# Ordering of the window-table matmuls against the per-node score pass on the tensor engine, and a marker semaphore in the layer-norm statistics

A Trainium2 kernel in raw Bass, reviewed for correctness before it was run.

## The reference

~~~python
import numpy as np
import jax
import jax.numpy as jnp
def _softmax(x, axis=-1):
    return jax.nn.softmax(x, axis=axis)
def _gelu(x):
    return jax.nn.gelu(x, approximate=True)
def _silu(x):
    return jax.nn.silu(x)
def _sigmoid(x):
    return jax.nn.sigmoid(x)
def _layernorm(x, axis=-1, eps=1e-05):
    m = jnp.mean(x, axis=axis, keepdims=True)
    v = jnp.var(x, axis=axis, keepdims=True)
    return (x - m) / jnp.sqrt(v + eps)
def _scatter_add(tgt, idx, src, axis=0):
    return tgt.at[idx].add(src)
def _segment_sum(src, seg, n):
    return jax.ops.segment_sum(src, seg, n)
kernel_name = 'mk_gnn_resnorm_d2_gnn_r8_69204c'
def setup_inputs(seed: int=0):
    np.random.seed(seed)
    _w = jnp.asarray
    def _rec_inputs():
        import jax
        import jax.numpy as jnp
        _gk = jax.random.key(seed)
        x = -0.0001006 + 1 * jax.random.normal(jax.random.fold_in(_gk, 1), (6250, 96), jnp.float32)
        src = jax.random.randint(jax.random.fold_in(_gk, 2), (200000,), 0, 6250, jnp.int32)
        dst = jnp.minimum((6250 * jax.random.uniform(jax.random.fold_in(_gk, 3), (200000,)) ** 2.0).astype(jnp.int32), 49999)
        _o = jnp.argsort(dst, stable=True)
        src = src[_o]
        dst = dst[_o]
        edge_attr_96 = -4.21973e-06 + 0.0999841 * jax.random.normal(jax.random.fold_in(_gk, 12), (200000, 96), jnp.float32)
        return (x, src, dst, edge_attr_96)
    x, src, dst, edge_attr_96 = _rec_inputs()
    def _L0_gnn_setup():
        import jax, jax.numpy as jnp
        import numpy as np
        N_NODES = 6250
        N_EDGES = 100000
        D_IN = 96
        D_OUT = 96
        NEG_SLOPE = 0.2
        key = jax.random.key(seed)
        k1, k2, k3, k4, k5 = jax.random.split(key, 5)
        x = jax.random.normal(k1, (N_NODES, D_IN), dtype=jnp.float32)
        W = jax.random.normal(k2, (D_IN, D_OUT), dtype=jnp.float32) * (1.0 / np.sqrt(D_IN))
        att_src = jax.random.normal(k3, (D_OUT,), dtype=jnp.float32) * 0.1
        att_dst = jax.random.normal(k4, (D_OUT,), dtype=jnp.float32) * 0.1
        bias = jnp.zeros((D_OUT,), dtype=jnp.float32)
        edge_index = jax.random.randint(k5, (2, N_EDGES), 0, N_NODES, dtype=jnp.int64)
        return {'x': x, 'W': W, 'att_src': att_src, 'att_dst': att_dst, 'bias': bias, 'edge_index': edge_index}
    _L0_gnn_all = _L0_gnn_setup()
    _L0_gnn_in = {k: v for k, v in _L0_gnn_all.items() if k in ('W', 'att_src', 'att_dst', 'bias')}
    del _L0_gnn_all
    def _L1_gnn_setup():
        import jax, jax.numpy as jnp
        import numpy as np
        N_NODES = 6250
        N_EDGES = 100000
        HID = 96
        def _gelu(x):
            return jax.nn.gelu(x, approximate=False)
        key = jax.random.key(seed)
        ks = jax.random.split(key, 12)
        s = 1.0 / np.sqrt(HID)
        return {'x_feat': jax.random.normal(ks[0], (N_NODES, HID), jnp.float32), 'bases': jax.random.normal(ks[1], (N_EDGES, HID), jnp.float32) * 0.1, 'W_pre': jax.random.normal(ks[2], (HID, HID), jnp.float32) * s, 'b_pre': jax.random.normal(ks[3], (HID,), jnp.float32) * s, 'W1': jax.random.normal(ks[4], (HID, HID), jnp.float32) * s, 'b1': jax.random.normal(ks[5], (HID,), jnp.float32) * s, 'W2': jax.random.normal(ks[6], (HID, HID), jnp.float32) * s, 'b2': jax.random.normal(ks[7], (HID,), jnp.float32) * s, 'src': jax.random.randint(ks[8], (N_EDGES,), 0, N_NODES, jnp.int32), 'dst': jax.random.randint(ks[9], (N_EDGES,), 0, N_NODES, jnp.int32)}
    _L1_gnn_all = _L1_gnn_setup()
    _L1_gnn_in = {k: v for k, v in _L1_gnn_all.items() if k in ('W_pre', 'b_pre', 'W1', 'b1', 'W2', 'b2')}
    del _L1_gnn_all
    return {'x': x, 'src': src, 'dst': dst, 'edge_attr_96': edge_attr_96, 'L0_gnn_W': _L0_gnn_in['W'], 'L0_gnn_att_src': _L0_gnn_in['att_src'], 'L0_gnn_att_dst': _L0_gnn_in['att_dst'], 'L0_gnn_bias': _L0_gnn_in['bias'], 'L1_gnn_W_pre': _L1_gnn_in['W_pre'], 'L1_gnn_b_pre': _L1_gnn_in['b_pre'], 'L1_gnn_W1': _L1_gnn_in['W1'], 'L1_gnn_b1': _L1_gnn_in['b1'], 'L1_gnn_W2': _L1_gnn_in['W2'], 'L1_gnn_b2': _L1_gnn_in['b2']}
def reference(x, src, dst, edge_attr_96, L0_gnn_W, L0_gnn_att_src, L0_gnn_att_dst, L0_gnn_bias, L1_gnn_W_pre, L1_gnn_b_pre, L1_gnn_W1, L1_gnn_b1, L1_gnn_W2, L1_gnn_b2):
    import jax
    import jax.numpy as jnp
    def _L0_gnn_ref(x, W, att_src, att_dst, bias, edge_index):
        import jax, jax.numpy as jnp
        import numpy as np
        N_NODES = 6250
        N_EDGES = 100000
        D_IN = 96
        D_OUT = 96
        NEG_SLOPE = 0.2
        N = x.shape[0]
        h = x @ W
        loops = jnp.arange(N, dtype=edge_index.dtype)
        src = jnp.concatenate([edge_index[0], loops])
        dst = jnp.concatenate([edge_index[1], loops])
        a_src = h @ att_src
        a_dst = h @ att_dst
        e = jax.nn.leaky_relu(a_src[src] + a_dst[dst], NEG_SLOPE)
        m = jax.ops.segment_max(e, dst, num_segments=N)
        e = jnp.exp(e - m[dst])
        denom = jax.ops.segment_sum(e, dst, num_segments=N)
        alpha = e / (denom[dst] + 1e-16)
        out = jax.ops.segment_sum(h[src] * alpha[:, None], dst, num_segments=N)
        return jnp.tanh(out + bias)
    def _L1_gnn_ref(x_feat, bases, W_pre, b_pre, W1, b1, W2, b2, src, dst):
        import jax, jax.numpy as jnp
        import numpy as np
        N_NODES = 6250
        N_EDGES = 100000
        HID = 96
        def _gelu(x):
            return jax.nn.gelu(x, approximate=False)
        n = x_feat.shape[0]
        h = _gelu(x_feat @ W_pre + b_pre)
        msg = h[src] * bases
        aggr = jax.ops.segment_sum(msg, dst, num_segments=n)
        x = x_feat + aggr
        y = _gelu(_gelu(x @ W1 + b1) @ W2 + b2)
        return x + y
    edge_index = jnp.stack([src, dst])
    x = _layernorm(x + _L0_gnn_ref(x, L0_gnn_W, L0_gnn_att_src, L0_gnn_att_dst, L0_gnn_bias, edge_index), axis=-1)
    x = _layernorm(x + _L1_gnn_ref(x, edge_attr_96, L1_gnn_W_pre, L1_gnn_b_pre, L1_gnn_W1, L1_gnn_b1, L1_gnn_W2, L1_gnn_b2, src, dst), axis=-1)
    return x
_drawn_inputs = setup_inputs
def setup_inputs(seed=0):
    import zlib
    import numpy as np
    out = dict(_drawn_inputs(seed))
    spreads = {'L0_gnn_bias': (0.0, 0.1)}
    factors = {'L1_gnn_b_pre': 3.024}
    for name, (base, spread) in spreads.items():
        noise = np.random.default_rng([zlib.crc32(name.encode()), seed]).standard_normal(out[name].shape)
        drawn = base * np.exp(spread * noise) if base else spread * noise
        out[name] = jnp.asarray(drawn.astype(out[name].dtype))
    for name, factor in factors.items():
        out[name] = (out[name] * factor).astype(out[name].dtype)
    return out
~~~

## The kernel before

This version deadlocked:

~~~text
DeadlockException: Deadlock detected!
simulate(): machine quiescent with 13 timeline(s) still parked — deadlock:
  core 0 I-1460: parked on DeviceAcquire { device: Engine { engine: PE, component: WAIT_STAGE }, role: OTHER, parts: DeviceParts { mask: 65535, mode: 0 } }
  core 0 I-1460: parked on SemWait { wait: SyncWait { sync_type: semaphore, id: 127, ant_name: Some("a_peak"), wait_mode: sem_ge_reg, wait_value: None, wait_reg: Some("PE_tmp_1457") }, receive_overhead_ns: 29 }
  core 0 I-2669: parked on SemWait { wait: SyncWait { sync_type: semaphore, id: 111, ant_name: Some("s_line"), wait_mode: sem_ge_imm, wait_value: Some(1), wait_reg: None }, receive_overhead_ns: 7 }
  core 0 I-2671: parked on DeviceAcquire { device: Engine { engine: DVE, component: WAIT_STAGE }, role: OTHER, parts: DeviceParts { mask: 65535, mode: 0 } }
  core 0 I-2672: parked on DeviceAcquire { device: Engine { engine: DVE, component: WAIT_STAGE }, role: OTHER, parts: DeviceParts { mask: 65535, mode: 0 } }
  core 0 I-2674: parked on DeviceAcquire { device: Engine { engine: DVE, component: WAIT_STAGE }, role: OTHER, parts: DeviceParts { mask: 65535, mode: 0 } }
  core 0 I-2677: parked on DeviceAcquire { device: Engine { engine: DVE, component: WAIT_STAGE }, role: OTHER, parts: DeviceParts { mask: 65535, mode: 0 } }
[cut]
~~~

~~~python
from contextlib import ExitStack
import concourse.bass as bass
from concourse import mybir
FP32 = mybir.dt.float32
INT32 = mybir.dt.int32
ALU = mybir.AluOpType
ACT = mybir.ActivationFunctionType
AX = mybir.AxisListType
P = 128
TILES = 8
SLOTS = 5
RING = 3
WIN = 72
NEG = -1e30
SLOPE = 0.2
EPS = 1e-5
CB = 4
def gnn(nc, x, src, dst, edge_attr, w0, att_src, att_dst, bias0, w_pre, b_pre, w1, b1, w2, b2, out):
    N, D = x.shape
    E = src.shape[0]
    GE = P * TILES
    GROUPS = -(-E // GE)
    ROUNDS = (GROUPS - 1) // SLOTS
    LAST = GROUPS - 1
    LAST_P = (E - LAST * GE) // TILES
    assert LAST == ROUNDS * SLOTS and LAST_P * TILES == E - LAST * GE
    D1 = D + 1
    D2 = D + 2
    CN = CB * P
    CHUNKS = -(-N // CN)
    LAST_N = N - (CHUNKS - 1) * CN
    assert LAST_N <= P and CHUNKS % RING == 1
    FULL = N // P
    NP = CHUNKS * CN
    assert NP >= N + WIN
    TG = GROUPS // 2
    assert GROUPS == 2 * TG and TG <= P
    MAXW = -(-(N - 1) // WIN)
    ctx = ExitStack()
    with ctx:
        def sb(name, shape, dt=FP32):
            return ctx.enter_context(nc.sbuf_tensor(name, shape, dt))
        def sem(name):
            return ctx.enter_context(nc.semaphore(name))
        def sems(name, n):
            return [sem(f"{name}{i}") for i in range(n)]
        table0 = nc.dram_tensor("table0", (N, D2), FP32, kind="Internal").ap()
        table1 = nc.dram_tensor("table1", (N, D), FP32, kind="Internal").ap()
        iota = sb("iota", [P, NP], mybir.dt.int16)
        adst = sb("adst", [P, NP])
        peak = sb("peak", [P, NP])
        acc = sb("acc", [D1, NP])
        x1 = sb("x1", [P, NP // P, D])
        src_i = sb("src_i", [P, SLOTS, TILES], INT32)
        dst_i = sb("dst_i", [P, SLOTS, TILES], INT32)
        rows = sb("rows", [P, SLOTS, TILES * D2])
        attr = sb("attr", [P, SLOTS, TILES * D])
        onehot = sb("onehot", [P, SLOTS, TILES * WIN])
        other = sb("other", [P, TILES * WIN])
        score = sb("score", [P, TILES * WIN])
        weight = sb("weight", [P, TILES * WIN])
        top = sb("top", [P, WIN])
        top_col = sb("top_col", [WIN, 1])
        top_diag = sb("top_diag", [WIN, WIN])
        cand = sb("cand", [P, WIN])
        newp = sb("newp", [P, WIN])
        drop = sb("drop", [D1, WIN])
        fade = sb("fade", [D1, WIN])
        fade_x = sb("fade_x", [D1, WIN])
        onehot_x = sb("onehot_x", [P, TILES * WIN])
        ident = sb("ident", [P, P])
        ones = sb("ones", [P, P])
        zeros = sb("zeros", [P, P])
        w0x = sb("w0x", [D1, D2])
        w0t = sb("w0t", [D, D])
        att = sb("att", [D, 2])
        w0att = sb("w0att", [D, 2])
        w0dst = sb("w0dst", [D, P])
        w0both = sb("w0both", [D, P])
        turn_b = sb("turn_b", [D1, D1])
        w_prex = sb("w_prex", [D1, D])
        w1s = sb("w1s", [D, D])
        w2s = sb("w2s", [D, D])
        b1s = sb("b1s", [D, 1])
        b2s = sb("b2s", [D, 1])
        xs = sb("xs", [P, RING, CB * D])
        colw = sb("colw", [D1, RING, CN])
        colv = sb("colv", [D1, RING, CN])
        zcol = sb("zcol", [P, CN])
        rowt = sb("rowt", [P, RING, CB * D2])
        rowu = sb("rowu", [P, RING, CB * D])
        den = sb("den", [P, RING, CB])
        rden = sb("rden", [P, RING, CB])
        bst = sb("bst", [P, CB, 6])
        mv = sb("mv", [P, RING, 2 * CB])
        var = sb("var", [P, RING, CB])
        rstd = sb("rstd", [P, RING, CB])
        minus_half = sb("minus_half", [P, CB])
        dsts = attr[0:TG, :, :].rearrange("p s n -> p (s n)")[:, 0:2 * GE].bitcast(INT32)\
            .rearrange("p (k e) -> p k e", k=2)
        low = sb("low", [TG, 2])
        high = sb("high", [TG, 2])
        steps_i = sb("steps_i", [TG, MAXW], INT32)
        more = sb("more", [TG, 2, MAXW])
        extra = sb("extra", [TG, 2])
        line = sb("line", [1, 2, GROUPS])
        upto = sb("upto", [1, GROUPS])
        run = sb("run", [1, GROUPS])
        win_tab = sb("win_tab", [1, 3, GROUPS], INT32)
        bank = [ctx.enter_context(nc.psum_tensor(f"bank{i}", [P, 512], FP32)) for i in range(8)]
        s_xa = sem("s_xa")
        s_xb = sem("s_xb")
        s_w0 = sem("s_w0")
        s_w = sem("s_w")
        s_turn = sem("s_turn")
        s_bias = sem("s_bias")
        s_dsts = sem("s_dsts")
        s_const = sem("s_const")
        s_fill = sem("s_fill")
        s_prep = sem("s_prep")
        s_prepc = sem("s_prepc")
        s_line = sem("s_line")
        s_tab0 = sem("s_tab0")
        s_tab = sem("s_tab")
        s_v = sem("s_v")
        a_x = sem("a_x")
        a_t = sem("a_t")
        a_tc = sem("a_tc")
        a_row = sem("a_row")
        a_rowc = sem("a_rowc")
        a_keep = sem("a_keep")
        a_st = sems("a_st", RING)
        a_free = sem("a_free")
        a_col = sem("a_col")
        a_colc = sem("a_colc")
        a_peak = sem("a_peak")
        m_col = sem("m_col")
        m_t = sem("m_t")
        m_rden = sem("m_rden")
        m_th = sem("m_th")
        m_var = sem("m_var")
        m_rstd = sem("m_rstd")
        m_x1 = sem("m_x1")
        m_kept = sem("m_kept")
        m_x1t = sem("m_x1t")
        m_colw = sem("m_colw")
        m_h = sem("m_h")
        m_g = sem("m_g")
        m_st = sems("m_st", RING)
        m_free = sem("m_free")
        m_v, m_vd = sem("m_v"), sem("m_vd")
        f_y1 = sem("f_y1")
        f_g1 = sem("f_g1")
        f_y2 = sem("f_y2")
        f_g2 = sem("f_g2")
        f_s = sem("f_s")
        f_t = sem("f_t")
        f_var = sem("f_var")
        f_rstd = sem("f_rstd")
        f_o = sem("f_o")
        f_st = sems("f_st", RING)
        f_free = sem("f_free")
        f_v = sem("f_v")
        class Edge:
            def __init__(self, n):
                self.src = sems(f"e{n}_src", SLOTS)
                self.dst = sems(f"e{n}_dst", SLOTS)
                self.attr = sems(f"e{n}_attr", SLOTS)
                self.rows = sems(f"e{n}_rows", SLOTS)
                self.go = sem(f"e{n}_go")
                self.free = sem(f"e{n}_free")
                self.pad = sem(f"e{n}_pad")
                self.acc = sem(f"e{n}_acc")
                self.v = sem(f"e{n}_v")
        class Top:
            def __init__(self, n):
                self.top = sem(f"{n}_top")
                self.topt = sem(f"{n}_topt")
                self.diag = sem(f"{n}_diag")
                self.topb = sem(f"{n}_topb")
                self.score = sem(f"{n}_score")
                self.w = sem(f"{n}_w")
        e0, e1 = Edge(0), Edge(1)
        t0, tx = Top("t0"), Top("tx")
        x0_acc, x1_acc = sem("x0_acc"), sem("x1_acc")
        x0_v, x1_v = sem("x0_v"), sem("x1_v")
        e1_hot, e1_msg, x1_hot = sem("e1_hot"), sem("e1_msg"), sem("x1_hot")
        p_top, px_top = bank[0][0:WIN, 0:P], bank[3][0:WIN, 0:P]
        p_topb, px_topb = bank[1][:, 0:WIN], bank[4][:, 0:WIN]
        p_acc0, px_acc0 = bank[2][0:D1, 0:WIN], bank[5][0:D1, 0:WIN]
        p_acc1, px_acc1 = [bank[i][0:D, 0:WIN] for i in range(SLOTS)], bank[5][0:D, 0:WIN]
        assert SLOTS <= 5
        def by_tile(t):
            return t.rearrange("p (j n) -> p j n", j=TILES)
        def rows0(u):
            return rows[:, u, :].rearrange("p (j d) -> p j d", j=TILES)
        def rows1(u):
            return rows[:, u, 0:TILES * D].rearrange("p (j d) -> p j d", j=TILES)
        def over_tiles(t):
            return t[:, None, :].broadcast_to([P, TILES, WIN])
        def over_window(t):
            return t[:, :, None].broadcast_to([P, TILES, WIN])
        def by_block(t, w=D):
            return t[:, 0:CB * w].rearrange("p (b d) -> p b d", d=w)
        def columns(c):
            return bass.ds(c * CN, CN)
        def groups(eng, body):
            with eng.Fori(0, ROUNDS) as it:
                for u in range(SLOTS):
                    body(it * SLOTS + u, it, u)
            return body(LAST, ROUNDS, 0)
        def chunks(eng, *stages, enter=None):
            most = max(lead for lead, _ in stages)
            rounds = (CHUNKS - most) // RING
            def peeled(t):
                for lead, body in stages:
                    if 0 <= t + lead < CHUNKS:
                        body(t + lead, (t + lead) % RING)
            for t in range(-most, 0):
                peeled(t)
            if enter:
                enter()
            with eng.Fori(0, rounds) as it:
                for u in range(RING):
                    for lead, body in stages:
                        body(it * RING + (u + lead), (u + lead) % RING)
            for t in range(rounds * RING, CHUNKS):
                peeled(t)
        class Steps:
            def __init__(self, eng, s, base, most):
                self.eng, self.s, self.base, self.n, self.most = eng, s, base, 0, most
            def step(self, ins):
                self.n += 1
                assert self.n <= self.most
                ins.then_inc(self.s, 1)
            def wait(self, n=None):
                self.eng.wait_ge(self.s, self.base + (n or self.n))
            def link(self, ins):
                self.step(ins)
                self.wait()
            def done(self):
                assert self.n == self.most
        block = ctx.enter_context(nc.Block())
        @block.sync
        def _(sp):
            part = 2 * CB
            sp.dma_start(w0x[0:D, 0:D], w0).then_inc(s_w0, 16)
            sp.dma_start(att[:, 0:1], att_src.rearrange("(d a) -> d a", a=1)).then_inc(s_w0, 16)
            sp.dma_start(att[:, 1:2], att_dst.rearrange("(d a) -> d a", a=1)).then_inc(s_w0, 16)
            sp.dma_start(x1[:, 0:part, :], x[0:part * P, :].rearrange("(b p) d -> p b d", p=P)).then_inc(s_xa, 16)
            sp.wait_ge(s_fill, 1)
            sp.dma_start(x1[:, part:FULL, :], x[part * P:FULL * P, :].rearrange("(b p) d -> p b d", p=P))\
                .then_inc(s_xb, 16)
            sp.dma_start(x1[0:N - FULL * P, FULL, :], x[FULL * P:N, :]).then_inc(s_xb, 16)
            sp.dma_start(w_prex[0:D, :], w_pre).then_inc(s_w, 16)
            sp.dma_start(w_prex[D:D1, :], b_pre.rearrange("(a d) -> a d", a=1)).then_inc(s_w, 16)
            sp.dma_start(w1s[:, :], w1).then_inc(s_w, 16)
            sp.dma_start(w2s[:, :], w2).then_inc(s_w, 16)
            sp.dma_start(b1s[:, :], b1.rearrange("(d a) -> d a", a=1)).then_inc(s_w, 16)
            sp.dma_start(b2s[:, :], b2.rearrange("(d a) -> d a", a=1)).then_inc(s_w, 16)
            sp.wait_ge(s_turn, 1)
            sp.dma_start(turn_b[D:D1, 0:D], bias0.rearrange("(a d) -> a d", a=1)).then_inc(s_bias, 16)
            def stores(dram, w, made, stored, free):
                sp.sem_inc(free, RING)
                with sp.Fori(0, CHUNKS // RING) as it:
                    for u in range(RING):
                        c = it * RING + u
                        sp.wait_ge(made, c + 1)
                        sp.dma_start(dram[bass.ds(c * CN, CN), :].rearrange("(b p) d -> p b d", p=P),
                                     by_block(rowt[:, u, :], w)).then_inc(stored[u], 16)
                        sp.wait_ge(stored[u], 16 * (it + 1))
                        sp.sem_inc(free, 1)
                sp.wait_ge(made, CHUNKS)
                sp.dma_start(dram[(CHUNKS - 1) * CN:N, :], rowt[0:LAST_N, 0, 0:w]).then_inc(stored[0], 16)
                sp.wait_ge(stored[0], 16 * (CHUNKS // RING + 1))
            def load_edges(e, attrs):
                def body(g, it, u):
                    n = LAST_P * TILES if g is LAST else GE
                    m = n // TILES
                    sp.wait_ge(e.free, g + 1)
                    sp.dma_start(src_i[0:m, u, :], src[bass.ds(g * GE, n)].rearrange("(p j) -> p j", j=TILES))\
                        .then_inc(e.src[u], 16)
                    if g is LAST:
                        sp.wait_ge(e.pad, 1)
                    sp.dma_start(dst_i[0:m, u, :], dst[bass.ds(g * GE, n)].rearrange("(p j) -> p j", j=TILES))\
                        .then_inc(e.dst[u], 16)
                    if attrs:
                        sp.dma_start(attr[0:m, u, :],
                                     edge_attr[bass.ds(g * GE, n), :].rearrange("(p j) d -> p (j d)", j=TILES))\
                            .then_inc(e.attr[u], 16)
                return body
            stores(table0, D2, a_rowc, a_st, a_free)
            groups(sp, load_edges(e0, False))
            stores(table1, D, m_g, m_st, m_free)
            groups(sp, load_edges(e1, True))
            stores(out, D, f_o, f_st, f_free)
        @block.gpsimd
        def _(pool):
            pool.memset(ident[:, :], 0.0).then_inc(s_const, 1)
            pool.wait_ge(s_const, 1)
            pool.affine_select(out=ident[:, :], in_=ident[:, :], compare_op=ALU.not_equal, fill=1.0,
                               base=0, pattern=[[-1, P]], channel_multiplier=1).then_inc(s_const, 1)
            pool.memset(minus_half[:, :], -0.5)
            pool.iota(steps_i[:, :], pattern=[[WIN, MAXW]], base=WIN, channel_multiplier=0).then_inc(s_const, 1)
            pool.iota(iota[:, :], pattern=[[1, NP]], base=0, channel_multiplier=0).then_inc(s_const, 1)
            def gather(e, table, width):
                def body(g, it, u):
                    pool.wait_ge(e.src[u], 16 * (it + 1))
                    pool.sem_inc(e.go, 1)
                    for j in range(TILES):
                        pool.indirect_dma_start(rows[:, u, j * width:(j + 1) * width], None, table,
                                                bass.IndirectOffsetOnAxis(ap=src_i[:, u, j:j + 1], axis=0))\
                            .then_inc(e.rows[u], 16)
                return body
            def written(stored):
                pool.wait_ge(stored[0], 16 * (CHUNKS // RING + 1))
                for u in range(1, RING):
                    pool.wait_ge(stored[u], 16 * (CHUNKS // RING))
            written(a_st)
            groups(pool, gather(e0, table0, D2))
            def keep(c, u):
                pool.wait_ge(m_x1, c + 1)
                pool.tensor_copy(x1[:, bass.ds(c * CB, CB), :], by_block(xs[:, u, :])).then_inc(m_kept, 1)
            def power(made, given):
                def body(c, u):
                    pool.wait_ge(made, c + 1)
                    pool.tensor_tensor(rstd[:, u, :], var[:, u, :], minus_half[:, :], ALU.pow).then_inc(given, 1)
                return body
            chunks(pool, (0, keep), (1, power(m_var, m_rstd)))
            written(m_st)
            groups(pool, gather(e1, table1, D))
            chunks(pool, (0, power(f_var, f_rstd)))
        @block.scalar
        def _(act):
            act.dma_start(dsts[:, 0, :], dst[0:TG * GE].rearrange("(p e) -> p e", e=GE)).then_inc(s_dsts, 16)
            act.dma_start(dsts[0:TG - 1, 1, :], dst[TG * GE:LAST * GE].rearrange("(p e) -> p e", e=GE))\
                .then_inc(s_dsts, 16)
            tail = E - LAST * GE
            rep = 64
            assert (GE - tail) % rep == 0 and tail >= rep
            act.dma_start(dsts[TG - 1:TG, 1, 0:tail], dst[LAST * GE:E].rearrange("(p e) -> p e", p=1))\
                .then_inc(s_dsts, 16)
            act.dma_start(dsts[TG - 1:TG, 1, tail:GE].rearrange("p (a b) -> p a b", b=rep),
                          dst[E - rep:E].rearrange("(p a b) -> p a b", p=1, a=1)
                          .broadcast_to([1, (GE - tail) // rep, rep])).then_inc(s_dsts, 16)
            def turned(c, u):
                act.wait_ge(a_t, c + 1)
                act.activation(colw[0:D, u, :], bank[u][0:D, :], ACT.Copy).then_inc(a_tc, 1)
            def columns0(c, u):
                act.wait_ge(a_col, c + 1)
                act.activation(acc[0:D, columns(c)], bank[u][0:D, :], ACT.Copy)
                act.activation(adst[:, columns(c)], bank[3 + u][:, :], ACT.Copy)
                act.activation(zcol[:, :], bank[6][:, :], ACT.Copy, scale=SLOPE).then_inc(a_colc, 1)
            act.wait_ge(s_fill, 2)
            chunks(act, (0, turned))
            chunks(act, (0, columns0))
            def weights(g, it, u):
                act.wait_ge(t0.score, g + 1)
                act.activation(fade[:, :], drop[:, :], ACT.Exp)
                act.activation(weight[:, :], score[:, :], ACT.Exp).then_inc(t0.w, 1)
                further = act.value_load(win_tab[0:1, 1, bass.ds(g, 1)], min_val=0, max_val=MAXW)
                with act.If(further > 0):
                    before = act.value_load(win_tab[0:1, 2, bass.ds(g, 1)], min_val=0, max_val=GROUPS * MAXW)
                    with act.Fori(0, further) as k:
                        act.wait_ge(tx.score, before + k + 1)
                        act.activation(fade_x[:, :], drop[:, :], ACT.Exp)
                        act.activation(weight[:, :], score[:, :], ACT.Exp).then_inc(tx.w, 1)
            act.wait_ge(s_tab, 1)
            groups(act, weights)
            act.wait_ge(e0.free, GROUPS + SLOTS)
            def sums(c, u):
                act.activation(colv[:, u, :], acc[:, columns(c)], ACT.Copy).then_inc(m_col, 1)
            def tanh(c, u):
                act.wait_ge(m_rden, c + 1)
                for b in range(CB):
                    last = act.activation(rowu[:, u, b * D:(b + 1) * D], bank[u][:, b * D1:b * D1 + D], ACT.Tanh,
                                          scale=rden[:, u, b:b + 1])
                last.then_inc(m_th, 1)
            def turned1(c, u):
                act.wait_ge(m_x1t, c + 1)
                act.activation(colw[0:D, u, :], bank[3 + u][0:D, :], ACT.Copy)
                act.activation(acc[0:D, columns(c)], bank[3 + u][0:D, :], ACT.Copy).then_inc(m_colw, 1)
            def gelu(c, u):
                act.wait_ge(m_h, c + 1)
                act.wait_ge(m_free, c + 1)
                act.activation(rowt[:, u, 0:CB * D], bank[3 + u][:, 0:CB * D], ACT.Gelu).then_inc(m_g, 1)
            chunks(act, (2, sums), (1, tanh), (0, turned1), (0, gelu))
            def gelu1(c, u):
                act.wait_ge(f_y1, c + 1)
                act.activation(colw[0:D, u, :], bank[u][0:D, :], ACT.Gelu, bias=b1s[:, 0:1]).then_inc(f_g1, 1)
            def gelu2(c, u):
                act.wait_ge(f_y2, c + 1)
                act.activation(colv[0:D, u, :], bank[3 + u][0:D, :], ACT.Gelu, bias=b2s[:, 0:1]).then_inc(f_g2, 1)
            chunks(act, (1, gelu1), (0, gelu2))
        @block.tensor
        def _(pe):
            pe.wait_ge(s_w0, 16 * 3)
            pe.wait_ge(s_const, 4)
            pe.wait_ge(s_fill, 2)
            pe.transpose(bank[7][0:D, 0:D], w0x[0:D, 0:D], ident[0:D, 0:D]).then_inc(s_prep, 1)
            pe.wait_ge(s_prepc, 1)
            pe.matmul(bank[7][0:D, 128:130], w0t[:, :], att[:, :], start=True, stop=True).then_inc(s_prep, 1)
            pe.wait_ge(s_prepc, 2)
            def turn(c, u):
                pe.wait_ge(a_x, c + 1)
                for b in range(CB):
                    last = pe.transpose(bank[u][0:D, b * P:(b + 1) * P], xs[:, u, b * D:(b + 1) * D], ident[:, :])
                last.then_inc(a_t, 1)
            def project(c, u):
                pe.wait_ge(a_tc, c + 1)
                for b in range(CB):
                    last = pe.matmul(bank[3 + u][:, b * D2:(b + 1) * D2], colw[:, u, b * P:(b + 1) * P], w0x[:, :],
                                     start=True, stop=True)
                last.then_inc(a_row, 1)
            chunks(pe, (1, turn), (0, project))
            def by_column(c, u):
                xt = peak[0:D, columns(c)]
                pe.matmul(bank[u][0:D, :], w0x[0:D, 0:D], xt, start=True, stop=True)
                pe.matmul(bank[3 + u][:, :], w0dst[:, :], xt, start=True, stop=True)
                pe.wait_ge(a_peak, c + 1)
                pe.matmul(bank[6][:, :], w0both[:, :], xt, start=True, stop=True).then_inc(a_col, 1)
            pe.wait_ge(a_rowc, CHUNKS)
            pe.wait_ge(a_keep, CHUNKS)
            chunks(pe, (0, by_column))
            pe.wait_ge(s_tab0, 1)
            for k in range(2):
                pe.matmul(bank[7][0:1, k * TG:(k + 1) * TG], low[:, k:k + 1], ident[0:TG, 0:TG], start=True, stop=True)
                last = pe.matmul(bank[7][0:1, GROUPS + k * TG:GROUPS + (k + 1) * TG], extra[:, k:k + 1],
                                 ident[0:TG, 0:TG], start=True, stop=True)
            last.then_inc(s_line, 1)
            pe.wait_ge(a_peak, CHUNKS + 1)
            pe.matmul(p_acc0, zeros[:, 0:D1], zeros[:, 0:WIN], start=True, stop=True).then_inc(e0.acc, 1)
            pe.wait_ge(s_tab, 1)
            def window0(t, top, topb, total, n, u, counted):
                pe.wait_ge(t.top, n)
                pe.transpose(top, peaks[:, :], ident[:, :]).then_inc(t.topt, 1)
                pe.wait_ge(t.diag, n)
                pe.matmul(topb, ones[0:WIN, :], top_diag[:, :], start=True, stop=True).then_inc(t.topb, 1)
                pe.wait_ge(t.w, n)
                for j in range(TILES):
                    last = pe.matmul(total, rows0(u)[:, j, 0:D1], by_tile(weight[:, :])[:, j, :],
                                     start=j == 0, stop=j == TILES - 1)
                last.then_inc(counted, 1)
            def attend(g, it, u):
                window0(t0, p_top, p_topb, p_acc0, g + 1, u, e0.acc)
                further = pe.value_load(win_tab[0:1, 1, bass.ds(g, 1)], min_val=0, max_val=MAXW)
                with pe.If(further > 0):
                    before = pe.value_load(win_tab[0:1, 2, bass.ds(g, 1)], min_val=0, max_val=GROUPS * MAXW)
                    with pe.Fori(0, further) as k:
                        window0(tx, px_top, px_topb, px_acc0, before + k + 1, u, x0_acc)
            peaks = top
            groups(pe, attend)
            pe.wait_ge(s_w, 16 * 6)
            pe.wait_ge(s_bias, 16)
            def sums(c, u):
                pe.wait_ge(m_col, c + 1)
                for b in range(CB):
                    last = pe.matmul(bank[u][:, b * D1:(b + 1) * D1], colv[:, u, b * P:(b + 1) * P], turn_b[:, :],
                                     start=True, stop=True)
                last.then_inc(m_t, 1)
            def turn1(c, u):
                pe.wait_ge(m_x1, c + 1)
                for b in range(CB):
                    last = pe.transpose(bank[3 + u][0:D, b * P:(b + 1) * P], xs[:, u, b * D:(b + 1) * D], ident[:, :])
                last.then_inc(m_x1t, 1)
            def project1(c, u):
                pe.wait_ge(m_colw, c + 1)
                for b in range(CB):
                    last = pe.matmul(bank[3 + u][:, b * D:(b + 1) * D], colw[:, u, b * P:(b + 1) * P], w_prex[:, :],
                                     start=True, stop=True)
                last.then_inc(m_h, 1)
            chunks(pe, (2, sums), (0, turn1), (0, project1))
            pe.wait_ge(m_g, CHUNKS)
            pe.matmul(p_acc1[SLOTS - 1], zeros[:, 0:D], zeros[:, 0:WIN], start=True, stop=True).then_inc(e1.acc, 1)
            def window1(total, hot, u, counted):
                for j in range(TILES):
                    last = pe.matmul(total, rows1(u)[:, j, :], by_tile(hot)[:, j, :],
                                     start=j == 0, stop=j == TILES - 1)
                last.then_inc(counted, 1)
            def gather_sum(g, it, u):
                pe.wait_ge(e1_hot, g + 1)
                pe.wait_ge(e1_msg, g + 1)
                window1(p_acc1[u], onehot[:, u, :], u, e1.acc)
                further = pe.value_load(win_tab[0:1, 1, bass.ds(g, 1)], min_val=0, max_val=MAXW)
                with pe.If(further > 0):
                    before = pe.value_load(win_tab[0:1, 2, bass.ds(g, 1)], min_val=0, max_val=GROUPS * MAXW)
                    with pe.Fori(0, further) as k:
                        pe.wait_ge(x1_hot, before + k + 1)
                        window1(px_acc1, onehot_x[:, :], u, x1_acc)
            groups(pe, gather_sum)
            pe.wait_ge(e1.free, GROUPS + SLOTS)
            def hidden(c, u):
                pe.matmul(bank[u][0:D, :], w1s[:, :], acc[0:D, columns(c)], start=True, stop=True).then_inc(f_y1, 1)
            def output(c, u):
                pe.wait_ge(f_g1, c + 1)
                pe.matmul(bank[3 + u][0:D, :], w2s[:, :], colw[0:D, u, :], start=True, stop=True).then_inc(f_y2, 1)
            def back(c, u):
                pe.wait_ge(f_s, c + 1)
                for b in range(CB):
                    last = pe.transpose(bank[3 + u][:, b * D:(b + 1) * D], colv[0:D, u, b * P:(b + 1) * P],
                                        ident[0:D, 0:D])
                last.then_inc(f_t, 1)
            chunks(pe, (0, back), (2, hidden), (1, output))
        @block.vector
        def _(v):
            v.memset(x1[:, N // P:NP // P, :], 0.0).then_inc(s_fill, 1)
            v.memset(ones[:, :], 1.0)
            v.memset(run[:, :], 1.0)
            v.memset(zeros[:, :], 0.0)
            v.memset(fade[:, :], 1.0)
            v.memset(colw[D:D1, :, :], 1.0)
            v.memset(acc[D:D1, :], 1.0)
            v.memset(w0x[D:D1, :], 0.0).then_inc(s_v, 1)
            v.wait_ge(s_v, 1)
            v.memset(w0x[D:D1, D:D1], 1.0)
            v.memset(w0x[0:D, D:D1], 0.0).then_inc(s_fill, 1)
            v.wait_ge(s_const, 2)
            v.tensor_copy(turn_b[:, :], ident[0:D1, 0:D1]).then_inc(s_turn, 1)
            v.wait_ge(s_prep, 1)
            v.tensor_copy(w0t[:, :], bank[7][0:D, 0:D]).then_inc(s_prepc, 1)
            v.wait_ge(s_prep, 2)
            v.tensor_copy(w0x[0:D, D1:D2], bank[7][0:D, 128:129])
            v.tensor_copy(w0att[:, :], bank[7][0:D, 128:130]).then_inc(s_v, 1)
            v.wait_ge(s_v, 2)
            v.tensor_scalar(w0dst[:, :], ones[0:D, :], w0att[:, 1:2], None, ALU.mult)
            v.tensor_scalar(w0both[:, :], ones[0:D, :], w0att[:, 0:1], w0att[:, 1:2], ALU.mult, ALU.add)\
                .then_inc(s_prepc, 1)
            v.wait_ge(s_xa, 16)
            def stage(c, u):
                v.tensor_copy(by_block(xs[:, u, :]), x1[:, bass.ds(c * CB, CB), :]).then_inc(a_x, 1)
            def keep_turned(c, u):
                v.wait_ge(a_tc, c + 1)
                v.tensor_copy(peak[0:D, columns(c)], colw[0:D, u, :]).then_inc(a_keep, 1)
            def copy_out(c, u):
                v.wait_ge(a_row, c + 1)
                v.wait_ge(a_free, c + 1)
                v.tensor_copy(rowt[:, u, :], bank[3 + u][:, 0:CB * D2]).then_inc(a_rowc, 1)
            chunks(v, (2, stage), (1, keep_turned), (0, copy_out), enter=lambda: v.wait_ge(s_xb, 32))
            v.sem_inc(a_peak, 1)
            v.wait_ge(s_dsts, 64)
            v.wait_ge(s_const, 4)
            v.tensor_reduce(low[:, :], dsts[:, :, :], AX.X, ALU.min)
            v.tensor_reduce(high[:, :], dsts[:, :, :], AX.X, ALU.max).then_inc(s_v, 1)
            v.wait_ge(s_v, 3)
            v.tensor_tensor(high[:, :], high[:, :], low[:, :], ALU.subtract).then_inc(s_v, 1)
            v.wait_ge(s_v, 4)
            v.tensor_tensor(more[:, :, :], high[:, :, None].broadcast_to([TG, 2, MAXW]),
                            steps_i[:, None, :].broadcast_to([TG, 2, MAXW]), ALU.is_ge).then_inc(s_v, 1)
            v.wait_ge(s_v, 5)
            v.tensor_reduce(extra[:, :], more[:, :, :], AX.X, ALU.add).then_inc(s_tab0, 1)
            v.wait_ge(s_line, 1)
            v.tensor_copy(line[:, :, :].rearrange("p a g -> p (a g)"), bank[7][0:1, 0:2 * GROUPS]).then_inc(s_v, 1)
            v.wait_ge(s_v, 6)
            v.tensor_copy(win_tab[:, 0:2, :], line[:, :, :])
            v.tensor_tensor_scan(upto[:, :], run[:, :], line[:, 1, :], 0.0, ALU.mult, ALU.add).then_inc(s_v, 1)
            v.wait_ge(s_v, 7)
            v.tensor_tensor(win_tab[:, 2, :], upto[:, :], line[:, 1, :], ALU.subtract).then_inc(s_tab, 1)
            v.wait_ge(s_tab, 1)
            def peaks(c, u):
                v.wait_ge(a_colc, c + 1)
                v.tensor_tensor(peak[:, columns(c)], bank[6][:, :], zcol[:, :], ALU.max).then_inc(a_peak, 1)
            chunks(v, (0, peaks))
            v.wait_ge(a_peak, CHUNKS + 1)
            v.sem_inc(e0.free, SLOTS - 1)
            v.sem_inc(e1.free, SLOTS - 1)
            prev_reg = v.alloc_register("prev_window")
            lo_reg = v.alloc_register("window")
            further_reg = v.alloc_register("further")
            at_reg = v.alloc_register("at_window")
            def load_window(g):
                return (v.value_load(win_tab[0:1, 0, bass.ds(g, 1)], min_val=0, max_val=N - 1),
                        v.value_load(win_tab[0:1, 1, bass.ds(g, 1)], min_val=0, max_val=MAXW))
            def set_window(before, now):
                v.reg_mov(prev_reg, before)
                v.reg_mov(lo_reg, now[0])
                v.reg_mov(further_reg, now[1])
            def window():
                return (v.snap(lo_reg, min_val=0, max_val=N - 1), v.snap(further_reg, min_val=0, max_val=MAXW),
                        v.snap(prev_reg, min_val=0, max_val=N - 1))
            def scores(st, lo, u, wait_rows):
                st.link(v.tensor_tensor(by_tile(other[:, :]), over_window(dst_i[:, u, :]),
                                        over_tiles(iota[:, bass.ds(lo, WIN)]), ALU.not_equal))
                if wait_rows:
                    wait_rows()
                st.link(v.scalar_tensor_tensor(by_tile(other[:, :]), by_tile(other[:, :]), NEG,
                                               over_window(rows0(u)[:, :, D1]), ALU.mult, ALU.add))
            def largest(t):
                v.tensor_reduce(top[:, :], other[:, :].rearrange("p (j n) -> p n j", j=TILES), AX.X, ALU.max)\
                    .then_inc(t.top, 1)
            def shift(st, lo):
                st.step(v.tensor_tensor(by_tile(score[:, :]), by_tile(other[:, :]),
                                        over_tiles(adst[:, bass.ds(lo, WIN)]), ALU.add))
            def new_peak(st, t, n, lo, p_top_, p_topb_, between=None, ahead=None):
                here = bass.ds(lo, WIN)
                v.wait_ge(t.topt, n)
                st.step(v.tensor_reduce(top_col[:, :], p_top_, AX.X, ALU.max))
                column = st.n
                if between:
                    between()
                st.wait(column)
                v.tensor_scalar(top_diag[:, :], ident[0:WIN, 0:WIN], top_col[:, 0:1], None, ALU.mult)\
                    .then_inc(t.diag, 1)
                v.scalar_tensor_tensor(score[:, :], score[:, :], SLOPE, score[:, :], ALU.mult, ALU.max)
                v.wait_ge(t.topb, n)
                st.link(v.tensor_tensor(cand[:, :], p_topb_, adst[:, here], ALU.add))
                st.link(v.scalar_tensor_tensor(cand[:, :], cand[:, :], SLOPE, cand[:, :], ALU.mult, ALU.max))
                st.link(v.tensor_tensor(newp[:, :], cand[:, :], peak[:, here], ALU.max))
                st.step(v.tensor_tensor(drop[:, :], peak[0:D1, here], newp[0:D1, :], ALU.subtract))
                v.tensor_tensor(by_tile(score[:, :]), by_tile(score[:, :]), over_tiles(newp[:, :]), ALU.subtract)\
                    .then_inc(t.score, 1)
                got = ahead() if ahead else None
                st.wait()
                st.step(v.tensor_tensor(peak[:, here], cand[:, :], peak[:, here], ALU.max))
                return got
            def pad_last(e):
                v.memset(dst_i[:, 0, :], -1).then_inc(e.pad, 1)
            STEPS0 = 10
            STEPSX = 11
            def attend(g, it, u):
                lo, further, prev = window()
                if g is LAST:
                    pad_last(e0)
                st = Steps(v, e0.v, g * STEPS0, STEPS0)
                v.wait_ge(e0.dst[u], 16 * (it + 1))
                scores(st, lo, u, lambda: v.wait_ge(e0.rows[u], 16 * TILES * (it + 1)))
                largest(t0)
                before_here = bass.ds(prev, WIN)
                v.wait_ge(e0.acc, g + 1)
                shift(st, lo)
                st.step(v.tensor_tensor(acc[:, before_here], acc[:, before_here], fade[:, :], ALU.mult))
                faded = st.n
                def add_before():
                    st.wait(faded)
                    v.tensor_tensor(acc[:, before_here], acc[:, before_here], p_acc0, ALU.add).then_inc(e0.free, 1)
                after = new_peak(st, t0, g + 1, lo, p_top, p_topb, add_before,
                                 None if g is LAST else lambda: load_window(g + 1))
                st.done()
                with v.If(further > 0):
                    before = v.value_load(win_tab[0:1, 2, bass.ds(g, 1)], min_val=0, max_val=GROUPS * MAXW)
                    v.reg_mov(at_reg, lo)
                    with v.Fori(0, further) as k:
                        v.wait_ge(e0.acc, g + 2)
                        v.reg_add(at_reg, at_reg, WIN)
                        at = v.snap(at_reg, min_val=0, max_val=N - 1)
                        n = v.snap(before + k, min_val=0, max_val=GROUPS * MAXW)
                        sx = Steps(v, x0_v, n * STEPSX, STEPSX)
                        scores(sx, at, u, None)
                        largest(tx)
                        shift(sx, at)
                        new_peak(sx, tx, n + 1, at, px_top, px_topb)
                        v.wait_ge(x0_acc, n + 1)
                        sx.link(v.tensor_tensor(acc[:, bass.ds(at, WIN)], acc[:, bass.ds(at, WIN)], fade_x[:, :], ALU.mult))
                        sx.link(v.tensor_tensor(acc[:, bass.ds(at, WIN)], acc[:, bass.ds(at, WIN)], px_acc0, ALU.add))
                        sx.done()
                if g is not LAST:
                    set_window(lo, after)
                return lo
            set_window(0, load_window(0))
            prev = groups(v, attend)
            v.wait_ge(e0.acc, GROUPS + 1)
            v.tensor_tensor(acc[:, bass.ds(prev, WIN)], acc[:, bass.ds(prev, WIN)], fade[:, :], ALU.mult).then_inc(s_v, 1)
            v.wait_ge(s_v, 8)
            v.tensor_tensor(acc[:, bass.ds(prev, WIN)], acc[:, bass.ds(prev, WIN)], p_acc0, ALU.add).then_inc(e0.free, 1)
            def statistics(st, y, u, made):
                for b in range(CB):
                    last = v.bn_stats(bst[:, b, :], y[:, b, :])
                st.link(last)
                for b in range(CB):
                    last = v.bn_aggr(mv[:, u, 2 * b:2 * b + 2], bst[:, b, :])
                st.link(last)
                v.tensor_scalar(var[:, u, :], mv[:, u, :].rearrange("p (b k) -> p b k", k=2)[:, :, 1], EPS, None,
                                ALU.add).then_inc(made, 1)
            def normed(to, y, u):
                for b in range(CB):
                    last = v.tensor_scalar(to[:, b, :], y[:, b, :], mv[:, u, 2 * b:2 * b + 1], rstd[:, u, b:b + 1],
                                           ALU.subtract, ALU.mult)
                return last
            def inverted(c, u):
                v.wait_ge(m_t, c + 1)
                st = Steps(v, m_vd, c, 1)
                st.link(v.tensor_scalar(den[:, u, :], by_block(bank[u][:, :], D1)[:, :, D], 1e-16, None, ALU.add))
                v.reciprocal(rden[:, u, :], den[:, u, :]).then_inc(m_rden, 1)
            def added(c, u):
                st = Steps(v, m_v, c * 3, 3)
                v.wait_ge(m_th, c + 1)
                y = by_block(rowu[:, u, :])
                st.link(v.tensor_tensor(y, y, x1[:, bass.ds(c * CB, CB), :], ALU.add))
                statistics(st, y, u, m_var)
                st.done()
            def norm1(c, u):
                v.wait_ge(m_rstd, c + 1)
                normed(by_block(xs[:, u, :]), by_block(rowu[:, u, :]), u).then_inc(m_x1, 1)
            chunks(v, (2, inverted), (0, norm1), (1, added))
            def message(g, it, u):
                lo, further, prev = window()
                if g is LAST:
                    pad_last(e1)
                v.wait_ge(e1.dst[u], 16 * (it + 1))
                v.tensor_tensor(by_tile(onehot[:, u, :]), over_window(dst_i[:, u, :]),
                                over_tiles(iota[:, bass.ds(lo, WIN)]), ALU.is_equal).then_inc(e1_hot, 1)
                v.wait_ge(e1.rows[u], 16 * TILES * (it + 1))
                v.wait_ge(e1.attr[u], 16 * (it + 1))
                v.tensor_tensor(rows[:, u, 0:TILES * D], rows[:, u, 0:TILES * D], attr[:, u, :], ALU.mult)\
                    .then_inc(e1_msg, 1)
                v.wait_ge(e1.free, g + SLOTS - 1)
                v.wait_ge(e1.acc, g + 1)
                here = bass.ds(prev, WIN)
                v.tensor_tensor(acc[0:D, here], acc[0:D, here], p_acc1[(u - 1) % SLOTS], ALU.add).then_inc(e1.free, 1)
                after = None if g is LAST else load_window(g + 1)
                with v.If(further > 0):
                    before = v.value_load(win_tab[0:1, 2, bass.ds(g, 1)], min_val=0, max_val=GROUPS * MAXW)
                    v.reg_mov(at_reg, lo)
                    with v.Fori(0, further) as k:
                        v.reg_add(at_reg, at_reg, WIN)
                        at = v.snap(at_reg, min_val=0, max_val=N - 1)
                        v.tensor_tensor(by_tile(onehot_x[:, :]), over_window(dst_i[:, u, :]),
                                        over_tiles(iota[:, bass.ds(at, WIN)]), ALU.is_equal).then_inc(x1_hot, 1)
                        v.wait_ge(x1_acc, before + k + 1)
                        v.wait_ge(e1.free, g + SLOTS)
                        v.tensor_tensor(acc[0:D, bass.ds(at, WIN)], acc[0:D, bass.ds(at, WIN)], px_acc1, ALU.add)\
                            .then_inc(x1_v, 1)
                        v.wait_ge(x1_v, before + k + 1)
                if g is not LAST:
                    set_window(lo, after)
                return lo
            set_window(0, load_window(0))
            v.wait_ge(m_g, CHUNKS)
            prev = groups(v, message)
            v.wait_ge(e1.acc, GROUPS + 1)
            v.wait_ge(e1.free, GROUPS + SLOTS - 1)
            v.tensor_tensor(acc[0:D, bass.ds(prev, WIN)], acc[0:D, bass.ds(prev, WIN)], p_acc1[0], ALU.add)\
                .then_inc(e1.free, 1)
            v.wait_ge(e1.free, GROUPS + SLOTS)
            def plus_input(c, u):
                v.wait_ge(f_g2, c + 1)
                v.tensor_tensor(colv[0:D, u, :], colv[0:D, u, :], acc[0:D, columns(c)], ALU.add).then_inc(f_s, 1)
            def residual(c, u):
                st = Steps(v, f_v, c * 3, 3)
                v.wait_ge(f_t, c + 1)
                y = by_block(rowu[:, u, :])
                st.link(v.tensor_tensor(y, by_block(bank[3 + u][:, :]), x1[:, bass.ds(c * CB, CB), :], ALU.add))
                statistics(st, y, u, f_var)
                st.done()
            def norm2(c, u):
                v.wait_ge(f_rstd, c + 1)
                v.wait_ge(f_free, c + 1)
                normed(by_block(rowt[:, u, :]), by_block(rowu[:, u, :]), u).then_inc(f_o, 1)
            chunks(v, (0, norm2), (1, residual), (2, plus_input))
_INS = ['x', 'src', 'dst', 'edge_attr_96', 'L0_gnn_W', 'L0_gnn_att_src', 'L0_gnn_att_dst', 'L0_gnn_bias',
        'L1_gnn_W_pre', 'L1_gnn_b_pre', 'L1_gnn_W1', 'L1_gnn_b1', 'L1_gnn_W2', 'L1_gnn_b2']
def kernel(**inputs):
    import numpy as _np
    import concourse.bacc as _bacc
    from concourse import mybir as _mybir
    from concourse.bass_utils import run_bass_kernel_spmd as _run
    nc = _bacc.Bacc("TRN2", target_bir_lowering=False, num_devices=1)
    arrays, args = {}, []
    for name in _INS:
        a = _np.ascontiguousarray(inputs[name])
        arrays[f"in_{name}_dram"] = a
        args.append(nc.dram_tensor(f"in_{name}_dram", a.shape, _mybir.dt.from_np(a.dtype), kind="ExternalInput").ap())
    shape = inputs['x'].shape
    args.append(nc.dram_tensor("out_0_dram", shape, _mybir.dt.float32, kind="ExternalOutput").ap())
    gnn(nc, *args)
    r = _run(nc, [arrays], core_ids=[0])
    return r.results[0]["out_0_dram"]
~~~

## The change

The kernel runs a graph-attention layer and a gated message layer, each followed by a residual layer norm, with hand-placed semaphores on all five engines. A small table gives each 1024-edge group its first destination and its number of extra 72-node windows. The change makes TensorE transpose the group minima and window counts right after the first projection, so that VectorE can build the table before it serves the per-column score pass. It also adds a semaphore that VectorE raises between the two halves of the layer-norm statistics.

~~~diff
--- before.py
+++ after.py
@@ -121,8 +121,9 @@
         s_prepc = sem("s_prepc")
         s_line = sem("s_line")
         s_tab0 = sem("s_tab0")
         s_tab = sem("s_tab")
+        s_mark = sem("s_mark")
         s_v = sem("s_v")
         a_x = sem("a_x")
         a_t = sem("a_t")
         a_tc = sem("a_tc")
@@ -412,8 +413,14 @@
                     last = pe.matmul(bank[3 + u][:, b * D2:(b + 1) * D2], colw[:, u, b * P:(b + 1) * P], w0x[:, :],
                                      start=True, stop=True)
                 last.then_inc(a_row, 1)
             chunks(pe, (1, turn), (0, project))
+            pe.wait_ge(s_tab0, 1)
+            for k in range(2):
+                pe.matmul(bank[7][0:1, k * TG:(k + 1) * TG], low[:, k:k + 1], ident[0:TG, 0:TG], start=True, stop=True)
+                last = pe.matmul(bank[7][0:1, GROUPS + k * TG:GROUPS + (k + 1) * TG], extra[:, k:k + 1],
+                                 ident[0:TG, 0:TG], start=True, stop=True)
+            last.then_inc(s_line, 1)
             def by_column(c, u):
                 xt = peak[0:D, columns(c)]
                 pe.matmul(bank[u][0:D, :], w0x[0:D, 0:D], xt, start=True, stop=True)
                 pe.matmul(bank[3 + u][:, :], w0dst[:, :], xt, start=True, stop=True)
@@ -421,14 +428,8 @@
                 pe.matmul(bank[6][:, :], w0both[:, :], xt, start=True, stop=True).then_inc(a_col, 1)
             pe.wait_ge(a_rowc, CHUNKS)
             pe.wait_ge(a_keep, CHUNKS)
             chunks(pe, (0, by_column))
-            pe.wait_ge(s_tab0, 1)
-            for k in range(2):
-                pe.matmul(bank[7][0:1, k * TG:(k + 1) * TG], low[:, k:k + 1], ident[0:TG, 0:TG], start=True, stop=True)
-                last = pe.matmul(bank[7][0:1, GROUPS + k * TG:GROUPS + (k + 1) * TG], extra[:, k:k + 1],
-                                 ident[0:TG, 0:TG], start=True, stop=True)
-            last.then_inc(s_line, 1)
             pe.wait_ge(a_peak, CHUNKS + 1)
             pe.matmul(p_acc0, zeros[:, 0:D1], zeros[:, 0:WIN], start=True, stop=True).then_inc(e0.acc, 1)
             pe.wait_ge(s_tab, 1)
             def window0(t, top, topb, total, n, u, counted):
@@ -664,8 +665,9 @@
             def statistics(st, y, u, made):
                 for b in range(CB):
                     last = v.bn_stats(bst[:, b, :], y[:, b, :])
                 st.link(last)
+                v.sem_inc(s_mark, 1)
                 for b in range(CB):
                     last = v.bn_aggr(mv[:, u, 2 * b:2 * b + 2], bst[:, b, :])
                 st.link(last)
                 v.tensor_scalar(var[:, u, :], mv[:, u, :].rearrange("p (b k) -> p b k", k=2)[:, :, 1], EPS, None,
~~~

## The check

The check is the build for the chip, then a run in the instruction-level simulator with its race detector on. The run must end, and the outputs must be finite and agree with the reference within bounds. The ways it can end:

A. it passes
B. a data race: two accesses to the same memory (SBUF, PSUM or DRAM) that nothing orders, a PSUM bank conflict among them
C. a semaphore race: a wait that different increments can meet, or an increment or clear that is not ordered with a wait and can change what the wait sees
D. deadlock or hang: instructions wait on each other for ever, whether the build finds the cycle, the simulator stops, or the run times out
E. NaN or inf turns up in an output or on the way
F. wrong values: finite, but they differ from the reference by more than the check allows
G. a read of memory that was never written or still holds another tile's data, or an access out of bounds
H. the build refuses the kernel: no space, an operand or instruction that the hardware rules do not allow, or a check of the builder such as low-precision accumulation
I. the chip stops the program with an error

## The review, before the run

Sizes: GROUPS = 196, ROUNDS = 39, LAST = 195, LAST_P = 40, CHUNKS = 13, LAST_N = 106, NP = 6656, TG = 98, MAXW = 87.

**The old cycle.** VectorE waits for `s_line` before it runs `peaks`. `by_column` for chunk 1 waits for `a_peak` 2, and only `peaks(0)` raises it from the initial 1. The `s_line` matmuls stood behind `by_column`. Now PE needs only `s_tab0`, which VectorE raises after `copy_out`, `s_dsts` 64 and `s_const` 4. None of these needs later PE work, so the cycle is gone.

**Bank 7.** Its earlier readers finish before `s_prepc` 2, and the new writes also follow `s_tab0`. `by_column` uses banks 0 to 6, so VectorE's copy of `line` meets no PE write. The four `start=True` matmuls use disjoint columns of 392. The Trainium skill's PSUM page says such a start clears bits over the bank, not data. `low` and `extra` are never rewritten.

**`by_column`.** Bank 6 and `zcol` are guarded by `a_peak` c+1. Bank `u` and bank `3+u` were released by the previous trip's wait. `peak[0:D]` is overwritten only after `a_colc`, hence after all three matmuls. The final wait is 14 = 1 + 13.

**`s_mark`.** VectorE raises it 26 times and nobody waits on it, as with `e.go`. The preceding `st.link` wait still stands before `bn_aggr` in the same in-order stream. `m_v` and `f_v` still count 3 per chunk. The kernel now has 130 named semaphores; the trace shows `s_line` at 111 and `a_peak` at 127, so ids end near 229.

**Attention loop.** `STEPS0` counts 2 + 1 + 1 + 1 + 3 + 1 + 1 = 10; `STEPSX` counts 11. `e0.acc` is 1 + 196, matching `GROUPS + 1`. `e0.free` is 4 + 196 + 1 = 201, matching `GROUPS + SLOTS`. Slot reuse at g waits for `attend(g-4)`, which waited for PE's window g-5. `fade`, `drop`, `score` and `weight` are ordered by `t0.score`, `t0.w` and `e0.acc`. The last group has `dst_i` at -1 behind `e.pad`; its stale indices and rows are valid and finite.

**First norm.** VectorE runs inverted(t+2), norm1(t), added(t+1); ACT runs sums(t+2), tanh(t+1), turned1(t), gelu(t). Tracing t = -2 to 1 shows no cycle. Banks `u` and `3+u`, `colv`, `rowu`, `rden` and `rowt` each have a chain back to the reader three chunks earlier.

**Message layer.** `p_acc1` rotates over banks 0 to 4, so VectorE reads bank u-1 while PE writes bank u. `e1.free` also ends at 201. The first add reads the zeroed bank 4.

**Last phase.** `hidden(c)` has no wait of its own, but `output(c-2)` waited for `f_g1`, which covers bank `u`. `output(c)` follows `back(c-1)`, whose `f_s` follows `residual(c-3)`.

**Least trust: `m_kept`.** No line waits on it, yet `residual` reads the `x1` that Pool's `keep` writes. keep(0) to keep(11) precede power(12), which norm1(12) awaited through `m_rstd`. keep(12) precedes Pool's next `power`, and norm2(11) awaits `f_rstd` before residual(12). The Trainium skill's GPSIMD page warns that Pool instructions are no barrier between cores. Here a later instruction's completion on all cores implies the earlier one's, so the order holds. The same chain protects `xs`.

**Numerics.** -1e30 stays finite through the leaky ReLU and gives zero weight. Padded columns keep denominator 1. The bias row in `turn_b` is multiplied by the denominator and divided out. Gelu is the exact form, as in the reference. `other`, `onehot` and all PSUM regions are written before they are read.

**Unproven.** Everything past `s_line` never ran in the earlier version. The extra-window branch is rarely taken: a group spans at most about 64 nodes against 72.

Chances: A 0.74, B 0.08, C 0.04, D 0.04, E 0.01, F 0.04, G 0.02, H 0.02, I 0.01.

Forecast: A.

## The result

The version passed the check.

## Why

**The cycle that the earlier run shows is gone.** In the earlier code, PE ran `chunks(pe, (0, by_column))` first, and the table matmuls ending in `last.then_inc(s_line, 1)` stood behind it. On VectorE, `v.wait_ge(s_line, 1)` stood first, and `chunks(v, (0, peaks))` behind it. The seed `v.sem_inc(a_peak, 1)` let only chunk 0 of `by_column` through. Chunk 1 needs `a_peak` at 2, and only `peaks(0)` raises it. So PE waited for VectorE and VectorE for PE, as the two `SemWait` lines on `a_peak` and `s_line` show.

Now the table matmuls wait only for `s_tab0`. VectorE raises it after `copy_out`, `s_dsts` at 64 and `s_const` at 4. All PE work that `copy_out` needs lies in `chunks(pe, (1, turn), (0, project))` or ahead of it, and so before the new wait. Moving the block one loop further up would have closed another cycle: `copy_out` waits for `a_row`, which `project` would then raise only after `s_tab0` (not run).

**Bank 7.** After the move, VectorE's copy of `bank[7][0:1, 0:2 * GROUPS]` can overlap `by_column`. Chunk 0 may start at once, because the seed comes before VectorE's wait for `s_line`. This is safe because `by_column` writes only banks 0 to 6. The same table in bank 6 would have raced with the third matmul (not run). The table takes 392 of 512 columns. The earlier readers of bank 7 are finished before `s_prepc` reaches 2, which PE awaited.

**The `s_line` count.** One increment sits on the last of four matmuls, and PE completes them in order. On the first of the four, it would have let VectorE copy columns not yet written (not run).

**The score pass.** `zcol` and bank 6 are held by `pe.wait_ge(a_peak, c + 1)` before the third matmul. `peaks` overwrites `peak[:, columns(c)]`, where the transposed input lies, only after `a_colc`. That semaphore follows `a_col`, which is raised on the last of the three readers. The total is 1 + 13 = 14, which matches `CHUNKS + 1`.

**The attention loop.** VectorE adds `p_acc0` to the previous window before it raises `t0.score`. PE overwrites that bank only after `t0.w`, which ACT raises after `t0.score`. `e0.acc` ends at 197 and `e0.free` at 201, as the final waits ask. Swapping `add_before` with the update that raises `t0.score` would have let PE overwrite an unread sum (not run).

**`x1` without a wait on `m_kept`.** Pool's stream orders `keep` before a later `power`, and VectorE awaits that `power` through `m_rstd` or `f_rstd` before `residual` reads the chunk.

**What is not settled.** The earlier run stopped at the cycle, so everything behind it first ran here, and only as a whole. `s_mark` is raised 26 times and awaited nowhere. By the code it orders nothing, but no run without it is shown. Whether any group took the `further > 0` branch is not shown either. With the squared draw of `dst`, a group in the sparsest part spans about 64 nodes on average against a window of 72, so the branch may not have run at all. The margin to the bounds is not shown.

## On a chip

The pass gives no chip timing or accuracy. The Trainium skill's page "ScalarE: Activation LUTs" allows `exp` tables an error budget of 400 ULP, and nothing shown says how much room the check's bounds leave. Nothing shown settles whether the fp32 identity matmuls carry the window starts exactly on silicon.

## The review in hindsight

The forecast was right. The deciding step was to set both streams in program order: `by_column` for chunk 1 needs `a_peak` 2, which comes only after `s_line`, while the moved block needs nothing from PE beyond `project`.

The second useful step was to ask what the moved block now runs beside. The review noted that `by_column` uses banks 0 to 6, so the copy out of bank 7 meets no PE write.

It also closed the `m_kept` suspicion by following Pool's order through `m_rstd` and `f_rstd`, and did not stop at the missing wait. It rightly kept the extra-window branch as unproven, and the pass does not show that branch either. No real flaw was found.

## What to carry to other kernels

When a block that raises a semaphore moves across a loop with a handshake, list the waits of both engines in program order. The block must stand after the work its inputs depend on, and before the first wait that its consumer satisfies only after it has waited for the block's semaphore. Then check which accesses the move newly allows to overlap, above all whether the loop writes the PSUM bank that the consumer is still reading. After a deadlock fix, treat all code behind the old stop as never run.
